# A change to a kernel

A Trainium2 kernel in Tile for eight cores. Each change is traced through the code before it is run; then its result is given, and at the end why.

## The inputs

From the reference program:

~~~python
kernel_name = 'mk_sandwich_d1_jaxref_r4_c8e2fa'
_drawn_inputs = setup_float32
def setup_float32(seed: int=0):
    np.random.seed(seed)
    _w = jnp.asarray
    def _L0_attn_setup():
        import jax, jax.numpy as jnp
        import numpy as np
        B, N, D = (2, 512, 256)
        H = 16
        HD = D // H
        ROPE_BASE = 10000.0
        def _rotate_half(t):
            t = t.reshape(*t.shape[:-1], -1, 2)
            x1, x2 = (t[..., 0], t[..., 1])
            return jnp.stack((-x2, x1), axis=-1).reshape(*t.shape[:-2], -1)
        def _apply_rope(t, cos, sin):
            return t * cos + _rotate_half(t) * sin
        key = jax.random.key(0)
        ks = jax.random.split(key, 5)
        s = 0.02
        return {'x': jax.random.normal(ks[0], (B, N, D), dtype=jnp.float32), 'qkv_w': jax.random.normal(ks[1], (3 * D, D), dtype=jnp.float32) * s, 'qkv_b': jax.random.normal(ks[2], (3 * D,), dtype=jnp.float32) * s, 'proj_w': jax.random.normal(ks[3], (D, D), dtype=jnp.float32) * s, 'proj_b': jax.random.normal(ks[4], (D,), dtype=jnp.float32) * s}
    _L0_attn_in = _L0_attn_setup()
    def _L0_ffn_setup():
        import jax, jax.numpy as jnp
        import numpy as np
        D_MODEL, D_FF, RANK = (256, 1024, 64)
        B, S = (4, 1024)
        key = jax.random.key(0)
        ks = jax.random.split(key, 7)
        return {'x': jax.random.normal(ks[0], (B, S, D_MODEL), dtype=jnp.float32), 'U1': jax.random.normal(ks[1], (D_MODEL, RANK), dtype=jnp.float32) * 0.02, 'V1': jax.random.normal(ks[2], (RANK, D_FF), dtype=jnp.float32) * 0.02, 'b1': jnp.zeros((D_FF,), dtype=jnp.float32), 'U2': jax.random.normal(ks[3], (D_FF, RANK), dtype=jnp.float32) * 0.02, 'V2': jax.random.normal(ks[4], (RANK, D_MODEL), dtype=jnp.float32) * 0.02, 'b2': jnp.zeros((D_MODEL,), dtype=jnp.float32)}
    _L0_ffn_in = _L0_ffn_setup()
    _d = {'L0_attn_x': _L0_attn_in['x'], 'L0_attn_qkv_w': _L0_attn_in['qkv_w'], 'L0_attn_qkv_b': _L0_attn_in['qkv_b'], 'L0_attn_proj_w': _L0_attn_in['proj_w'], 'L0_attn_proj_b': _L0_attn_in['proj_b'], 'L0_ffn_U1': _L0_ffn_in['U1'], 'L0_ffn_V1': _L0_ffn_in['V1'], 'L0_ffn_b1': _L0_ffn_in['b1'], 'L0_ffn_U2': _L0_ffn_in['U2'], 'L0_ffn_V2': _L0_ffn_in['V2'], 'L0_ffn_b2': _L0_ffn_in['b2']}
    _x0 = _d['L0_attn_x']
    _d['L0_attn_x'] = jax.random.normal(jax.random.fold_in(jax.random.key(0), 1), (8, 1024, 256), dtype=_x0.dtype)
    del _x0
    return _d
def setup_float32(seed=0):
    import zlib
    import numpy as np
    out = dict(_drawn_inputs(seed))
    spreads = {'L0_ffn_b1': (0.0, 0.1), 'L0_ffn_b2': (0.0, 0.1)}
    factors = {'L0_ffn_U1': 3.368, 'L0_ffn_V1': 3.797}
    for name, (base, spread) in spreads.items():
        noise = np.random.default_rng([zlib.crc32(name.encode()), seed]).standard_normal(out[name].shape)
        drawn = base * np.exp(spread * noise) if base else spread * noise
        out[name] = jnp.asarray(drawn.astype(out[name].dtype))
    for name, factor in factors.items():
        out[name] = (out[name] * factor).astype(out[name].dtype)
    return out
def setup_inputs():
    return {k: jnp.asarray(v).astype(jnp.bfloat16) for k, v in setup_float32(0).items()}
~~~

## The kernel

This version passes the check below. Parts that the changes do not touch are left out, as marked.

~~~python
import numpy as np
import concourse.bass as bass
from concourse import mybir
BF = mybir.dt.bfloat16
F32 = mybir.dt.float32
ALU = mybir.AluOpType
ACT = mybir.ActivationFunctionType
P = 128
NT = 8
D = 256
H = 16
HD = 16
EPS = 1e-5
GROUPS = [list(range(8))]
def input_shard_spec():
    return {"L0_attn_x": (("core_a", "core_b", "hbm"), None, None)}
def _tables():
    inv = 1.0 / 10000.0 ** (np.arange(0, HD, 2, dtype=np.float32) / np.float32(HD))
    fr = np.arange(NT * P, dtype=np.float32)[:, None] * inv[None, :].astype(np.float32)
    cos, sin = np.cos(fr), np.sin(fr)
    t = np.stack([np.concatenate([cos, cos], 1), np.concatenate([-sin, sin], 1)], axis=1)
    t = t.reshape(NT, P, 2, HD).transpose(1, 0, 2, 3)
    return np.ascontiguousarray(t.reshape(P, NT * 2 * HD).astype(np.float32))
XB, POOLXN = 0.5, 1.2
GP = 1.2
FILL0, FILL, WARM, FORCE = 0.6, 1500.0, 6.5, 900.0
def _block_mask():
    i = np.arange(P) // HD
    return (i[:, None] == i[None, :]).astype(np.float32)
class _Buf:
    def __init__(self, tags, make, name):
        self.tags, self.make, self.name = tags, make, name
        self.ops, self.tag, self.t = [], None, None
    def __getitem__(self, idx):
        return self.t[idx]
class _Op:
    pass
class _Graph:
    def __init__(self):
        self.ops, self.last, self.readers = [], {}, {}
        self.serial = False
        self.ext = {}
    def op(self, engs, fn, r=(), w=(), prio=0.0, lat=0.0, after=(), t0=0.0, cols=None, behind=()):
        if self.serial:
            for v in list(r) + list(w):
                if isinstance(v, _Buf) and v.t is None:
                    v.t = v.make(v.tags[0])
            fn(engs[0][0] if isinstance(engs, list) else engs[0])
            return None
        o = _Op()
        o.engs = engs if isinstance(engs, list) else [engs]
        o.fn, o.prio, o.lat, o.i = fn, prio, lat, len(self.ops)
        o.deps, o.start, o.eng = set(after), None, None
        o.bufs = []
        o.min = t0
        o.behind = list(behind)
        o.cols = o.engs[0][1] * 1150 if cols is None else cols
        for v in r:
            if v in self.last:
                o.deps.add(self.last[v])
            o.min = max(o.min, self.ext.get(v, 0.0))
            self.readers.setdefault(v, []).append(o)
        for v in w:
            if v in self.last:
                o.deps.add(self.last[v])
            for q in self.readers.get(v, []):
                if q is not o:
                    o.deps.add(q)
            self.last[v] = o
            self.readers[v] = []
        for v in list(r) + list(w):
            if isinstance(v, _Buf) and o not in v.ops:
                v.ops.append(o)
                o.bufs.append(v)
        self.ops.append(o)
        return o
    def run(self, nbufs, filler, window=0.25):
        free = {}
        alloc = {t: [] for t in nbufs}
        pend = list(self.ops)
        def buf_time(tag):
            a = alloc[tag]
            if len(a) < nbufs[tag]:
                return 0.0
            b = a[len(a) - nbufs[tag]]
            m = 0.0
            for q in b.ops:
                if q.start is None:
                    return None
                m = max(m, q.end + 0.1)
            return m
        table = [None]
        while pend:
# ... lines 94 to 109 left out
            for t, o in ready:
                for b in o.bufs:
                    if b.tag is None:
                        for tg in b.tags:
                            wait.setdefault(tg, []).append((o.prio, t))
            for strict in (True, False):
                cand = {}
                for t, o in ready:
                    tags, need = {}, {}
                    ok = True
                    for b in o.bufs:
                        if b.tag is None:
                            best = None
                            for tg in b.tags:
# ... lines 124 to 129 left out
                                else:
                                    k = len(a) + n - nbufs[tg]
                                    v = None
                                    if k < len(a) and all(q.start is not None for q in a[k].ops):
                                        v = max(q.end + 0.1 for q in a[k].ops)
                                if v is None:
                                    continue
                                if strict and tg == "S" and any(p < o.prio and tr <= max(t, v) + 0.6 for p, tr in wait[tg]):
                                    continue
                                if best is None or v < best[0]:
                                    best = (v, tg)
                            if best is None:
                                ok = False
                                break
                            need[best[1]] = need.get(best[1], 0) + 1
                            tags[b] = best[1]
                            t = max(t, best[0])
                    if not ok:
                        continue
                    for e, dur, *_ in o.engs:
                        te = t
                        for q in o.deps:
                            te = max(te, q.end + (0.1 if q.eng != e else 0.0 if e in ("pe", "none") else 0.12) + q.lat)
                        te = max(te, free.get(e, 0.0))
                        cand.setdefault(e, []).append((te, o.prio, o.i, o, dur, tags))
# ... lines 155 to 158 left out
            for e, cs in cand.items():
                t0 = min(c[0] for c in cs)
                c = min((c for c in cs if c[0] <= t0 + window), key=lambda c: (c[1], c[2]))
                if best is None or c[0] < best[1][0]:
                    best = (e, c)
# ... lines 164 to 169 left out
            tab = getattr(o, "table", None)
            if tab is not None:
                if table[0] is not None and table[0] != tab:
                    dur += 1.3
                table[0] = tab
            if e == "pe" and t > WARM:
                dur *= 0.55 if o.cols != 272 else 0.95
            o.start, o.end, o.eng = t, t + dur, e
# ... lines 178 to 181 left out
            pend.remove(o)
        pe = sorted((o for o in self.ops if o.eng == "pe"), key=lambda o: o.start)
        fills = []
        t, debt = FILL0, 0.0
        for o in pe:
            gap = max(o.start - t, 0.0)
            debt = min(debt + gap * FILL, 3000.0)
# ... lines 189 to 203 left out
def kernel(tc, ins, outs):
    nc = tc.nc
    ET = mybir.EngineType
# ... lines 207 to 213 left out
    ):
        every = [keep.tile([P, 8, D], BF, name=f"every{i}") for i in range(NT + 1)]
        again_r = nc.dram_tensor("again_r", [8, P, NT * D], BF)
# ... lines 217 to 219 left out
def _emit(tc, nc, out, ins, cst, keep, work, psum, every, again_r, cc):
    G = _Graph()
    x = ins["L0_attn_x"]
    nbufs = {"S": 3, "A": 1, "M": 1}
    def pbuf(tags, shape, dt, name):
        tags = [tags] if isinstance(tags, str) else tags
        return _Buf(tags, lambda tg: psum[tg].tile(shape, dt, name=name, tag=tg), name)
    def wbuf(shape, dt, name, n=2):
        if G.serial:
            name, n = "again_" + name, 1
        nbufs.setdefault(name, n)
        return _Buf([name], lambda tg: work.tile(shape, dt, name=name, bufs=n), name)
    x0 = keep.tile([P, D], BF, name="x0")
    x1t = keep.tile([P, D], BF, name="x1t")
    x23 = keep.tile([P, 2, D], BF, name="x23")
    x47 = keep.tile([P, 4, D], BF, name="x47")
    xt = [x0[:], x1t[:]] + [x23[:, j, :] for j in range(2)] + [x47[:, j, :] for j in range(4)]
    xk = ["x0", "x1", "x23", "x23", "x47", "x47", "x47", "x47"]
    wqk = cst.tile([P, 4, D], BF, name="wqk")
    wv = cst.tile([P, 2, D], BF, name="wv")
    biasb = cst.tile([P, 3 * D + 64], BF, name="biasb")
    tab = cst.tile([P, NT, 2, HD], F32, name="tab")
    tabb = cst.tile([P, NT, 2, HD], BF, name="tabb")
    bmf = cst.tile([P, P], F32, name="bmf")
    ebias = cst.tile([P, 1], F32, name="ebias")
    onec = cst.tile([P, P], BF, name="onec")
    unsafe_i = cst.tile([P, 1], mybir.dt.int32, name="unsafe_i")
# ... lines 247 to 259 left out
    ident = cst.tile([P, P], BF, name="ident")
    warm = cst.tile([P, 512], BF, name="warm")
    ones0 = cst.tile([P, P], BF, name="ones0")
    mhalf = cst.tile([P, 4], F32, name="mhalf")
    pads = [cst.tile([P, 2 * H, 32], BF, name=f"pad{b}") for b in range(2)]
    wT = cst.tile([P, 2, 3 * D], BF, name="wT")
    wp_nat = cst.tile([P, 2, D], BF, name="wp_nat")
    u1 = cst.tile([P, 2, 64], BF, name="u1")
    v1 = cst.tile([P, 1024], BF, name="v1")
    u2 = cst.tile([P, 8, P], BF, name="u2")
    v2 = cst.tile([P, D], BF, name="v2")
    bpu = cst.tile([P, D + 64], BF, name="bpu")
    bpb = cst.tile([P, D + 64], F32, name="bpb")
    pwu = cst.tile([P, 2, D + 64], BF, name="pwu")
    u1c = cst.tile([P, 2, 64], BF, name="u1c")
    pbc = cst.tile([P, 2, 1], BF, name="pbc")
    mean1 = cst.tile([P, P], BF, name="mean1")
    ptok = [cst.tile([P, P], BF, name=f"ptok{b}") for b in range(3)]
    e64 = cst.tile([P, 1], F32, name="e64")
    va = [keep.tile([P, H + 4, HD + 1], BF, name=f"va{j}") for j in range(NT)]
    qT = [keep.tile([P, 4, P], BF, name=f"qT{j}") for j in range(NT)]
    kT = [keep.tile([P, 4, P], BF, name=f"kT{j}") for j in range(NT)]
# ... lines 282 to 287 left out
    nc.gpsimd.memset(biasb[:, 3 * D:], 0.0)
    nc.gpsimd.memset(ones0[:], 0.0)
    nc.gpsimd.memset(ones0[0:1, :], 1.0)
    nc.gpsimd.memset(pads[0][:, H:2 * H, HD:HD + 1], 1.0)
    nc.vector.memset(pads[1][:], 0.0)
# ... lines 293 to 295 left out
    def sp(fn, w, prio, r=()):
        G.op(("sp", 0.4), lambda e: fn(), r=r, w=w, prio=prio, lat=2.3, t0=prio - 8)
    def pool(fn, dur, w, prio, r=()):
        G.op(("pool", dur), lambda e: fn(), r=r, w=w, prio=prio, t0=prio - 8)
    def late_loads():
        sp(lambda: nc.sync.dma_start(u1[:], ins["L0_ffn_U1"].rearrange("(a p) r -> p a r", p=P)), ["u1"], 13)
        sp(lambda: nc.sync.dma_start(wp_nat[:], ins["L0_attn_proj_w"].rearrange("(a p) d -> p a d", p=P)), ["wp"], 14)
        sp(lambda: nc.sync.dma_start(pbc[:], ins["L0_attn_proj_b"].rearrange("(a p one) -> p a one", p=P, one=1)), ["pbc"], 14)
        pool(lambda: nc.gpsimd.memset(mean1[:], 1.0 / D), .15, ["mean1"], 14)
        pool(lambda: nc.gpsimd.memset(bpu[:], 0.0), .4, ["bpu"], 14)
        sp(lambda: nc.sync.dma_start(bpu[0:1, 0:D], ins["L0_attn_proj_b"][:].unsqueeze(0)), ["bpu"], 15)
        for b in range(3):
            pool(lambda b=b: nc.gpsimd.memset(ptok[b][:], 0.0), .15, [f"ptok{b}"], 16 + b)
# ... lines 309 to 319 left out
    def center(t, key, prio, t0):
        st = cst.tile([P, 6], F32, name=f"cst_{key}")
        mv = cst.tile([P, 2], F32, name=f"cmv_{key}")
        def go(e):
            nc.vector.bn_stats(st[:], t)
            nc.vector.bn_aggr(mv[:], st[:])
            nc.vector.tensor_scalar(t, t, mv[:, 0:1], None, op0=ALU.subtract)
        G.op(("dve", 0.7), go, r=[key], w=[key], prio=prio, t0=t0)
    def fold_u1():
        cm = pbuf("M", [P, 64], F32, "cm_ps")
        def g1(e):
            for c in range(2):
                nc.tensor.matmul(cm[:], lhsT=mean1[:], rhs=u1[:, c, :], start=c == 0, stop=c == 1)
        G.op(("pe", 0.15), g1, r=["u1", "mean1"], w=[cm], prio=9, lat=.11)
        G.op(("dve", 0.2), lambda e: nc.vector.tensor_tensor(
            u1c[:], u1[:], cm[:].unsqueeze(1).to_broadcast([P, 2, 64]), op=ALU.subtract),
            r=["u1", cm], w=["u1c"], prio=9)
    def guard():
# ... lines 338 to 340 left out
        def gram(e):
            for a in range(4):
                col = slice(a * P, a * P + P)
                for c in range(2):
                    nc.tensor.matmul(gp[:][:, a, :], lhsT=wT[:, c, col], rhs=wT[:, c, col], start=c == 0, stop=False)
                nc.tensor.matmul(gp[:][:, a, :], lhsT=biasqk[0:1, col], rhs=biasqk[0:1, col], start=False, stop=True)
        G.op(("pe", 2.0), gram, r=["wT", "biasqk"], w=[gp], prio=GP, lat=.11)
        gm = wbuf([P, 2, P], F32, "gm", 1)
        gs = wbuf([P, 2], F32, "gs", 1)
        def sq(e):
            for a in range(2):
                nc.scalar.activation(gm[:], gp[:][:, a::2, :], ACT.Square, accum_out=gs[:][:, a:a + 1])
        G.op(("act", 0.8), sq, r=[gp], w=[gm, gs], prio=GP)
        hp = pbuf("M", [P, 2], F32, "hsum_ps")
        G.op(("pe", 0.2), lambda e: nc.tensor.matmul(hp[:], lhsT=bmf[:], rhs=gs[:], start=True, stop=True),
             r=["bmf", gs], w=[hp], prio=GP, lat=.11)
        fl = wbuf([P, 2], BF, "fl", 1)
# ... lines 358 to 360 left out
        def count(e):
            for a in range(2):
                nc.tensor.matmul(cp[:], lhsT=onec[:], rhs=fl[:][:, a:a + 1], start=a == 0, stop=a == 1)
        G.op(("pe", 0.15), count, r=[fl, "onec"], w=[cp], prio=GP, lat=.11)
        G.op(("dve", 0.12), lambda e: nc.vector.tensor_scalar(
            ebias[:], cp[:], 2.0 * P, -1e30, op0=ALU.is_lt, op1=ALU.mult), r=[cp], w=["ebias"], prio=GP)
# ... lines 367 to 371 left out
    again_o = keep.tile([P, NT, D], BF, name="again_o")
    def look(e):
        unsafe.append(nc.values_load(unsafe_i[0:1, 0:1], engines=guard_engines, min_val=0, max_val=1,
                                     skip_runtime_bounds_check_because="it is the result of a comparison"))
    def true_maxima():
        A, S = psum["A"], psum["S"]
        cmask = work.tile([P, P], F32, name="s_mask", bufs=1)
        pad = work.tile([P, H, 32], BF, name="s_pad", bufs=1)
# ... lines 380 to 383 left out
        cmaskT = work.tile([P, P], F32, name="s_maskT", bufs=1)
# ... lines 385 to 387 left out
        for i in range(NT):
            mx = work.tile([P, H], F32, name="s_mx", bufs=1)
            for h in range(H):
                r, t = h % 4, h // 4
                sc = S.tile([P, 8, P], F32, name="s_sc", tag="S")
                for kb in range(i + 1):
                    nc.tensor.matmul(sc[:, kb, :], lhsT=qT[i][32 * r:32 * r + HD, t, :],
                                     rhs=kT[kb][32 * r:32 * r + HD, t, :], start=True, stop=True)
                nc.vector.tensor_tensor(sc[:, i, :], sc[:, i, :], cmask[:], op=ALU.add)
                nc.vector.reduce_max(mx[:, h:h + 1], sc[:, 0:i + 1, :].rearrange("p a k -> p (a k)"),
                                     axis=mybir.AxisListType.X)
            for g in range(4):
                tp = A.tile([P, P], BF, name="s_back", tag="A")
                nc.tensor.transpose(tp[:], qT[i][:, g, :], ident[:])
                nc.vector.tensor_copy(pad[:, 4 * g:4 * g + 4, :], tp[:].rearrange("p (h d) -> p h d", d=32))
            nc.vector.tensor_scalar(pad[:, :, HD:HD + 1], mx[:].unsqueeze(2), -1.0, None, op0=ALU.mult)
            for g in range(4):
                tp = A.tile([P, P], BF, name="s_back", tag="A")
                nc.tensor.transpose(tp[:], pf[:, g * P:(g + 1) * P], ident[:])
                nc.vector.tensor_copy(qT[i][:, g, :], tp[:])
        G.serial = True
        for i in range(NT):
            again = wbuf([P, H, HD], BF, "at")
            again.t = again.make(None)
            for h in range(H):
                r, t = h % 4, h // 4
                sc = S.tile([P, 8, P], F32, name="s_sT", tag="S")
                for kb in range(i + 1):
                    nc.tensor.matmul(sc[:, kb, :], lhsT=kT[kb][32 * r:32 * r + 32, t, :],
                                     rhs=qT[i][32 * r:32 * r + 32, t, :], start=True, stop=True)
                nc.vector.tensor_tensor(sc[:, i, :], sc[:, i, :], cmaskT[:], op=ALU.add)
                p = work.tile([P, 8, P], BF, name="s_p", bufs=1)
                nc.scalar.activation(p[:, 0:i + 1, :], sc[:, 0:i + 1, :], ACT.Exp, scale=0.25)
                o = A.tile([P, HD + 1], F32, name="s_o", tag="A")
                for kb in range(i + 1):
                    nc.tensor.matmul(o[:], lhsT=p[:, kb, :], rhs=va[kb][:, h, :], start=kb == 0, stop=kb == i)
                rec = work.tile([P, 1], F32, name="s_rec", bufs=1)
                nc.vector.reciprocal(rec[:], o[:, HD:HD + 1])
# ... lines 426 to 436 left out
    def fold_weights(fw=0):
        wtr(wp_nat, 0, 2, "pwT", "wp", 22.0 + fw, lambda c: pwu[:, c, 0:D], False, tag="M", engs=["dve"], t0=14)
        for c in range(2):
            center(pwu[:, c, 0:D], f"pwT.{c}", 24 + fw, 14 + fw)
        pu = pbuf("M", [P, 3, 64], F32, "pu_ps")
        def g2(e):
            for m in range(2):
                for c in range(2):
                    nc.tensor.matmul(pu[:][:, m, :], lhsT=wp_nat[:, c, m * P:(m + 1) * P], rhs=u1c[:, c, :],
                                     start=c == 0, stop=c == 1)
            for c in range(2):
                nc.tensor.matmul(pu[:][0:1, 2, :], lhsT=pbc[:, c, :], rhs=u1c[:, c, :], start=c == 0, stop=c == 1)
        G.op(("pe", 0.6), g2, r=["wp", "u1c", "pbc"], w=[pu], prio=23, lat=.11)
        def g3(e):
            nc.vector.tensor_copy(pwu[:, :, D:D + 64], pu[:][:, 0:2, :])
            nc.vector.tensor_copy(bpu[0:1, D:D + 64], pu[:][0:1, 2, :])
        G.op(("dve", 0.4), g3, r=[pu, "bpu"], w=["pwuU", "bpuU"], prio=23)
        center(bpu[:, 0:D], "bpu", 24 + fw, 14 + fw)
        bb = pbuf("M", [P, D + 64], F32, "bb_ps")
        G.op(("pe", 0.3), lambda e: nc.tensor.matmul(bb[:], lhsT=ones0[:], rhs=bpu[:], start=True, stop=True),
             r=["ones0", "bpu", "bpuU"], w=[bb], prio=25, lat=.11)
        G.op(("dve", 0.4), lambda e: nc.vector.tensor_copy(bpb[:], bb[:]), r=[bb], w=["bpb"], prio=25)
        center(v2[:], "v2", 60, 24)
    def evac(engs, dst, src, r, w, prio, cols, after=()):
        opts = []
        for e in engs:
            opts.append((e, 0.07 + cols * (0.00052 if e == "dve" else 0.00083)) if e == "dve" else (e, 0.19 + cols * 0.00083))
        def go(e):
            (nc.vector.tensor_copy if e == "dve" else nc.scalar.copy)(dst(), src())
        return G.op(opts, go, r=r, w=w, prio=prio, after=after)
    def stats(srcs, reads, name, n, prio, fast=False, t0=0.0, act=False):
        st = wbuf([P, n, 6], F32, f"st{n}", 6)
        if name == "l1":
            mv = keep.tile([P, n, 2], F32, name=f"l1mv_{len(G.ops)}")
            ve = keep.tile([P, n], F32, name=f"l1ve_{len(G.ops)}")
            rr = keep.tile([P, n], F32, name=f"l1rr_{len(G.ops)}")
            km, kv, kr = f"mv{prio}", f"ve{prio}", f"rr{prio}"
        else:
            mv = km = wbuf([P, n, 2], F32, f"mv{n}", 8)
            ve = kv = wbuf([P, n], F32, f"ve{n}", 8)
            rr = kr = wbuf([P, n], F32, f"rr{n}", 8)
        if act:
            junk = wbuf([P, D], BF, "junk", 2)
            sm = keep.tile([P, 2, n], F32, name="sm")
            nm = keep.tile([P, n], F32, name="nm")
            def total(e):
                for a in range(n):
                    nc.scalar.activation(junk[:], srcs[a](), ACT.Identity, accum_out=sm[:, 0, a:a + 1])
            def mean(e):
                nc.gpsimd.tensor_scalar(nm[:], sm[:, 0, :], -1.0 / D, None, op0=ALU.mult)
                nc.gpsimd.tensor_scalar(mv[:][:, :, 0], sm[:, 0, :], 1.0 / D, None, op0=ALU.mult)
            def squares(e):
                for a in range(n):
                    nc.scalar.activation(junk[:], srcs[a](), ACT.Square, bias=nm[:, a:a + 1], accum_out=sm[:, 1, a:a + 1])
            G.op(("act", 0.4 * n), total, r=reads, w=[junk, "sm"], prio=prio, t0=t0)
            G.op(("pool", 0.4), mean, r=["sm"], w=["nm", km], prio=prio)
            G.op(("act", 0.4 * n), squares, r=reads + ["nm"], w=[junk, "sq"], prio=prio)
            G.op(("pool", 0.2), lambda e: nc.gpsimd.tensor_scalar(
                mv[:][:, :, 1], sm[:, 1, :], 1.0 / D, None, op0=ALU.mult), r=["sq"], w=[km], prio=prio)
        else:
            for a in range(n):
                def go(e, a=a):
                    nc.vector.bn_stats(st[:][:, a, :], srcs[a]())
                    nc.vector.bn_aggr(mv[:][:, a, :], st[:][:, a, :])
                    if fast:
                        nc.vector.tensor_scalar(ve[:], mv[:][:, :, 1], EPS, None, op0=ALU.add)
                G.op(("dve", 0.53 + .2 * fast), go, r=reads + [st, km] * (a > 0), w=([st, km] + [kv] * fast) * (a == 0) + [f"{id(mv)}.{a}"], prio=prio, t0=t0)
            G.op(("none", 0.0), lambda e: None, r=[f"{id(mv)}.{a}" for a in range(n)], w=[km] + [kv] * fast, prio=prio)
        def rs(e):
            if not fast:
                nc.gpsimd.tensor_scalar(ve[:], mv[:][:, :, 1], EPS, None, op0=ALU.add)
            nc.gpsimd.tensor_tensor(rr[:], ve[:], mhalf[:, 0:n], op=ALU.pow)
        G.op(("pool", 0.85 + 0.15 * (n - 1) - .25 * fast), rs, r=[km] + [kv] * fast, w=[kr] + [kv] * (not fast), prio=prio)
        return mv, ve, rr, km, kv, kr
    def transpose_to(srcs, reads, n, tags, name, dst, wkeys, prio, engs):
        ps = pbuf(tags, [P, 2, n, P], BF, f"T_ps{n}")
        def go(e):
            for a in range(n):
                s = srcs[a]()
                for c in range(2):
                    nc.tensor.transpose(ps[:][:, c, a, :], s[:, c * P:(c + 1) * P], ident[:])
        G.op(("pe", 0.21 * n), go, r=list(reads) + ["ident"], w=[ps], prio=prio, lat=.11)
        evac(engs, lambda: dst[:], lambda: ps[:], [ps], wkeys, prio + .1, 256 * n)
    T0, TS = 10.5, 1.83
    slots = [(i, d) for i in range(NT) for d in range(i + 1)]
    first = {i: slots.index((i, 0)) for i in range(NT)}
    def tslot(n):
        return T0 + TS * n
    xnk, ve1, s2, kprep, r1s, sds = {}, {}, {}, {}, {}, {}
    def prep(js, tags, engs, halves=False, fast=False, early=False, t0=0.0):
        n = len(js)
        prio = tslot(first[js[0]]) - (9.5 if js[0] < 2 else 8.2 if js[0] == 2 else 13)
        mv, ve, rr, km, kv, kr = stats([lambda j=j: xt[j] for j in js], [xk[j] for j in js], "l1", n, prio, fast, t0, js[0] == 2)
        xn = keep.tile([P, n, D], BF, name=f"xn_{js[0]}")
        kx = f"xn_{js[0]}"
        def ap(e):
            for a, j in enumerate(js):
                (nc.vector if e == "dve" else nc.gpsimd).tensor_scalar(xn[:, a, :], xt[j], mv[:][:, a, 0:1], rr[:][:, a:a + 1],
                                        op0=ALU.subtract, op1=ALU.mult)
        G.op([("dve", 0.27 * n, 0.0 if fast else XB), ("pool", POOLXN * n)], ap, r=[km, kr] + [xk[j] for j in js], w=[kx], prio=prio + .5)
        sd = keep.tile([P, n], F32, name=f"sd_{js[0]}")
        s2t = keep.tile([P, n], F32, name=f"s2_{js[0]}")
        def sdgo(e):
            nc.gpsimd.tensor_tensor(sd[:], ve[:], rr[:], op=ALU.mult)
            nc.gpsimd.tensor_scalar(s2t[:], sd[:], 2.0 / D, None, op0=ALU.mult)
        G.op(("pool", 0.35), sdgo, r=[kv, kr], w=[f"sd_{js[0]}"], prio=prio + 9, t0=8)
        xnT = wbuf([P, 2, n, P], BF, f"xnT{n}", 2)
        transpose_to([lambda a=a: xn[:, a, :] for a in range(n)], [kx], n, tags, "xnT", xnT, [xnT], prio + 1, engs)
        for a, j in enumerate(js):
            for c0, c1 in ([(D, 2 * D), (0, D)] if halves else [(0, 2 * D)]):
                w, h0, hn = c1 - c0, c0 // HD, (c1 - c0) // HD
                pr = tslot(first[j]) - (9.5 if j < 2 else 11 if j < 4 else 9.5) + (.1 if halves and c0 == 0 else 0)
                qk = pbuf(tags, [P, w], F32, f"qk_ps{w}")
                def mm(e, a=a, qk=qk, c0=c0, c1=c1):
                    for c in range(2):
                        nc.tensor.matmul(qk[:], lhsT=xnT[:][:, c, a, :], rhs=wT[:, c, c0:c1], start=c == 0,
                                         stop=c == 1 and not early)
                    if early:
                        nc.tensor.matmul(qk[:], lhsT=ones0[:], rhs=biasqk[:, c0:c1], start=False, stop=True)
                G.op(("pe", 0.0017 * w * (1.5 if early else 1)), mm, r=[xnT, "wT", "ones0"] + ["biasqk"] * early, w=[qk], prio=pr, lat=.11)
                qb = wbuf([P, w], BF, f"qb{w}", 2)
                if early:
                    evac(engs, lambda qb=qb: qb[:], lambda qk=qk: qk[:], [qk], [qb], pr + .2, w * 2)
                else:
                    G.op(("dve", 0.07 + .00105 * w), lambda e, qb=qb, qk=qk, c0=c0, c1=c1: nc.vector.tensor_tensor(
                        qb[:], qk[:], biasqk[:, c0:c1], op=ALU.add), r=[qk, "biasqk"], w=[qb], prio=pr + .2)
                t1 = wbuf([P, w], BF, f"t1_{w}", 2)
                t2 = wbuf([P, w], BF, f"t2_{w}", 2)
                pad = pads[j % 2]
                pks = [f"pad{j % 2}{x}" for x in (("k",) if c0 else (("q",) if w == D else ("q", "k")))]
                def r1(e, j=j, qb=qb, t1=t1, hn=hn):
                    nc.vector.tensor_tensor(
                        t1[:].rearrange("p (h d) -> p h d", d=HD), qb[:].rearrange("p (h d) -> p h d", d=HD),
                        tabb[:, j, 0, :].unsqueeze(1).to_broadcast([P, hn, HD]), op=ALU.mult)
                G.op(("dve", 0.07 + .00053 * w), r1, r=[qb, "tabb"], w=[t1], prio=pr + .4)
                def r2(e, j=j, qb=qb, t2=t2, hn=hn):
                    (nc.vector if e == "dve" else nc.gpsimd).tensor_tensor(
                        t2[:].rearrange("p (h a d) -> p h a d", a=2, d=8),
                        qb[:].rearrange("p (h a d) -> p h a d", a=2, d=8)[:, :, ::-1, :],
                        tabb[:, j, 1, :].rearrange("p (a d) -> p a d", d=8).unsqueeze(1).to_broadcast([P, hn, 2, 8]),
                        op=ALU.mult)
                G.op(("dve", 0.07 + .00053 * w) if w == D else [("dve", 0.34, XB / 2), ("pool", 1.11)], r2, r=[qb, "tabb"], w=[t2], prio=pr + .4)
                def r3(e, t1=t1, t2=t2, pad=pad, j=j, h0=h0, hn=hn):
                    (nc.vector if e == "dve" else nc.gpsimd).tensor_tensor(
                        pad[:, h0:h0 + hn, 0:HD], t1[:].rearrange("p (h d) -> p h d", d=HD),
                        t2[:].rearrange("p (h d) -> p h d", d=HD), op=ALU.add)
                G.op(("dve", 0.07 + .00053 * w) if w == D else [("dve", 0.34, XB), ("pool", 1.1)], r3,
                     r=[t1, t2], w=pks, prio=pr + .5)
                ng = w // 64
                tp = pbuf(tags, [P, ng, P], BF, f"qkT_ps{ng}")
                def tr(e, tp=tp, pad=pad, h0=h0, ng=ng):
                    pf = pad[:].rearrange("p h d -> p (h d)")
                    for g in range(ng):
                        nc.tensor.transpose(tp[:][:, g, :], pf[:, h0 * 32 + g * P:h0 * 32 + (g + 1) * P], ident[:])
                G.op(("pe", 0.11 * ng), tr, r=pks + ["ident"], w=[tp], prio=pr + .6, lat=.11)
                if w == 2 * D:
                    evac(engs, lambda j=j: kT[j][:], lambda tp=tp: tp[:][:, 4:8, :], [tp], [f"kT{j}"], pr + .7, 512)
                dst, kd = (kT, "kT") if c0 else (qT, "qT")
                evac(engs, lambda j=j, dst=dst: dst[j][:], lambda tp=tp: tp[:][:, 0:4, :], [tp], [f"{kd}{j}"], pr + .7, 512)
        for a, j in enumerate(js):
            vp = pbuf(tags, [P, D + 64], F32, "v_ps")
            def vm(e, a=a, vp=vp):
                for c in range(2):
                    nc.tensor.matmul(vp[:][:, 0:D], lhsT=xnT[:][:, c, a, :], rhs=wT[:, c, 512:768], start=c == 0,
                                     stop=c == 1 and not early)
                if early:
                    nc.tensor.matmul(vp[:][:, 0:D], lhsT=ones0[:], rhs=biasb[:, 512:768], start=False, stop=True)
                for c in range(2):
                    nc.tensor.matmul(vp[:][:, D:D + 64], lhsT=xnT[:][:, c, a, :], rhs=u1c[:, c, :], start=c == 0, stop=c == 1)
            pr = tslot(first[j]) - 1
            G.op(("pe", 0.55 + .21 * early), vm, r=[xnT, "wTv", "u1c", "biasb", "ones0"], w=[vp], prio=pr, lat=.11)
            def vg(e, j=j, vp=vp):
                d, v = va[j][:, :, 0:HD], vp[:].rearrange("p (h d) -> p h d", d=HD)
                if e == "act":
                    nc.scalar.copy(d, v)
                elif early:
                    nc.vector.tensor_copy(d, v)
                else:
                    nc.vector.tensor_tensor(d, v, biasb[:, 512:].rearrange("p (h d) -> p h d", d=HD), op=ALU.add)
            G.op([("dve", 0.4), ("act", .5)] if early else ("dve", 0.4), vg, r=[vp, "biasb"], w=[f"va{j}"], prio=pr + .1)
            xnk[j], ve1[j], s2[j], kprep[j] = xn[:, a, :], ve[:][:, a:a + 1], s2t[:, a:a + 1], f"sd_{js[0]}"
            r1s[j], sds[j] = rr[:][:, a:a + 1], sd[:, a:a + 1]
    exp_ops, s_ops = {}, {}
    def attention(n, avb, after_s=(), after_e=()):
# ... lines 621 to 623 left out
        def sc(e):
            for s, (t, kb) in enumerate(blocks):
                for r in range(4):
                    nc.tensor.matmul(
                        sts[r // 2][:][:, r % 2, s, :],
                        lhsT=kT[kb][32 * r:32 * r + 32, t, :], rhs=qT[i][32 * r:32 * r + 32, t, :],
                        start=True, stop=True)
        kbs = sorted(set(kb for _, kb in blocks))
        s_ops[n] = G.op(("pe", 0.55), sc, r=[f"qT{i}"] + [f"kT{kb}" for kb in kbs], w=sts,
                        prio=tslot(n) - 3, lat=.11, after=after_s, cols=512)
        pts = []
        for a in range(2):
            p = wbuf([P, 2, 4, P], BF, "PT", 14)
            def ex(e, a=a, p=p):
                if i < 2:
                    nc.scalar.activation(p[:], sts[a][:], ACT.Exp, scale=0.25, bias=ebias[:])
                else:
                    nc.scalar.activation(p[:], sts[a][:], ACT.Exp, scale=0.25)
# ... lines 642 to 651 left out
                        def mk(e, p=p, s=s):
                            nc.gpsimd.affine_select(
                                p[:][:, :, s, :], p[:][:, :, s, :], pattern=[[0, 2], [1, P]],
                                compare_op=ALU.is_ge, fill=0.0, base=0, channel_multiplier=-1)
                        G.op(("pool", 0.36), mk, r=[p], w=[p], prio=tslot(n) + 1)
            pts.append(p)
        def avm(e):
            fill["tile"], fill["begun"], fill["off"] = i, True, d == i
            for s, (t, kb) in enumerate(blocks):
                for r in range(4):
                    h = 4 * t + r
                    nc.tensor.matmul(
                        avb[:][:, h * (HD + 1):(h + 1) * (HD + 1)], lhsT=pts[r // 2][:][:, r % 2, s, :], rhs=va[kb][:, h, :],
                        start=d == 0 and s == 0 and r == 0, stop=kb == max(i - 1, 0), skip_group_check=True)
        G.op(("pe", 0.45), avm, r=pts + [f"va{kb}" for kb in kbs], w=[avb], prio=tslot(n) + 2, lat=.11, cols=272)
    fill = {"tile": 0, "begun": False, "off": False, "free": 0.0}
    def filler(now):
        if fill["off"] or now < fill["free"]:
            return
        b = avs[fill["tile"]]
        if b.t is None:
            b.t = b.make("A")
        nc.tensor.matmul(b.t[:, 272:512], lhsT=warm[:, 0:P], rhs=warm[:, 0:240], start=not fill["begun"], stop=True,
                         skip_group_check=True)
    at = {}
    def norm(i, avb, prio):
        rec = wbuf([P, H], F32, "rec", 2)
        t = wbuf([P, H, HD], BF, "at", 5)
        def go(e):
            av = avb[:][:, 0:H * (HD + 1)].rearrange("p (h d) -> p h d", d=HD + 1)
            fill["tile"], fill["begun"], fill["off"], fill["free"] = i + 1, False, False, o.end + 0.25
            nc.vector.tensor_scalar(rec[:], av[:, :, HD], 1e-31, None, op0=ALU.max)
            nc.vector.reciprocal(rec[:], rec[:])
            nc.vector.tensor_tensor(t[:], av[:, :, 0:HD], rec[:].unsqueeze(2).to_broadcast([P, H, HD]), op=ALU.mult)
        o = G.op(("dve", 0.8), go, r=[avb], w=[rec, t], prio=prio)
        at[i] = t
    x1c, pT = {}, {}
    def back(tiles, prio, tags, engs, direct=False):
        n = len(tiles)
        aT = wbuf([P, 2, n, P], BF, f"aT{n}", 2)
        transpose_to([lambda i=i: at[i][:].rearrange("p h d -> p (h d)") for i in tiles], [at[i] for i in tiles],
                     n, tags, "aT", aT, [aT], prio, engs)
        for a, i in enumerate(tiles):
            back1(i, aT, a, prio + .3 + .2 * a, tags, engs, direct)
    def back1(i, aT, a, prio, tags, engs, direct):
        y = pbuf(tags, [P, D + 64], F32, "y_ps")
        def pj(e):
            for c in range(2):
                nc.tensor.matmul(y[:], lhsT=aT[:][:, c, a, :], rhs=pwu[:, c, :], start=c == 0, stop=c == 1 and not direct)
            if direct:
                nc.tensor.matmul(y[:], lhsT=ones0[:], rhs=bpu[:], start=False, stop=True)
        G.op(("pe", 0.55 + .27 * direct), pj, r=[aT, "pwT.0", "pwT.1", "pwuU", "bpu", "bpuU", "ones0"], w=[y],
             prio=prio, lat=.11)
        if direct:
            src = y
        else:
            src = wbuf([P, D + 64], F32, "ys", 3)
            G.op(("dve", 0.4), lambda e: nc.vector.tensor_tensor(src[:], y[:], bpb[:], op=ALU.add),
                 r=[y, "bpb"], w=[src], prio=prio + .2)
        mv, ve, rr, km, kv, kr = stats([lambda: src[:][:, 0:D]], [src], "l2", 1, prio + .3, direct)
        junk = wbuf([P, D], BF, "junk", 2)
        cov = wbuf([P, 1], F32, "cov", 4)
        G.op(("dve", 0.45), lambda e: nc.vector.scalar_tensor_tensor(
            junk[:], xnk[i], s2[i], src[:][:, 0:D], op0=ALU.mult, op1=ALU.mult, accum_out=cov[:]),
            r=[src, kprep[i]], w=[junk, cov], prio=prio + .4)
        tt = wbuf([P, 2], F32, "tt", 4)
        r2 = wbuf([P, 1], F32, "r2", 4)
        def vgo(e):
            nc.gpsimd.tensor_scalar(tt[:][:, 0:1], mv[:][:, 0, 1:2], rr[:], cov[:], op0=ALU.mult, op1=ALU.add)
            nc.gpsimd.tensor_scalar(tt[:][:, 1:2], tt[:][:, 0:1], rr[:], ve1[i], op0=ALU.mult, op1=ALU.add)
            nc.gpsimd.tensor_tensor(r2[:], tt[:][:, 1:2], mhalf[:, 0:1], op=ALU.pow)
        def vdve(e):
            nc.vector.tensor_scalar(tt[:][:, 0:1], mv[:][:, 0, 1:2], rr[:], cov[:], op0=ALU.mult, op1=ALU.add)
            nc.vector.tensor_scalar(tt[:][:, 1:2], tt[:][:, 0:1], rr[:], ve1[i], op0=ALU.mult, op1=ALU.add)
        if direct:
            G.op(("dve", 0.34), vdve, r=[km, kr, cov], w=[tt], prio=prio + .5)
            G.op(("pool", 0.51), lambda e: nc.gpsimd.tensor_tensor(r2[:], tt[:][:, 1:2], mhalf[:, 0:1], op=ALU.pow),
                 r=[tt], w=[r2], prio=prio + .5)
        else:
            G.op(("pool", 1.35), vgo, r=[km, kr, cov], w=[tt, r2], prio=prio + .5)
        p1 = wbuf([P, 64], F32, "p1", 3)
        rq = wbuf([P, 2], F32, "rq", 4)
        G.op(("pool", 0.15), lambda e: nc.gpsimd.tensor_tensor(rq[:][:, 0:1], rr[:], r1s[i], op=ALU.mult),
             r=[kr, kprep[i]], w=[rq], prio=prio + .45)
        G.op(("dve", 0.2), lambda e: nc.vector.scalar_tensor_tensor(
            p1[:].rearrange("p (h d) -> p h d", d=HD), src[:][:, D:D + 64].rearrange("p (h d) -> p h d", d=HD),
            rq[:][:, 0:1], va[i][:, H:H + 4, 0:HD], op0=ALU.mult, op1=ALU.add),
            r=[src, rq, f"va{i}"], w=[p1], prio=prio + .7)
        x1 = x1c[i] if G.serial else keep.tile([P, D], F32, name=f"x1_{i}")
        G.op(("dve", 0.38), lambda e: nc.vector.scalar_tensor_tensor(
            x1[:], src[:][:, 0:D], rr[:], xt[i], op0=ALU.mult, op1=ALU.add), r=[src, kr], w=[f"x1_{i}"], prio=201 if direct else prio + 1.0)
        pk = ptok[i % 3]
        G.op(("dve", 0.22), lambda e: nc.vector.tensor_scalar(
            pk[:, 0:64], p1[:], r2[:], sds[i], op0=ALU.mult, op1=ALU.mult), r=[p1, r2, kprep[i]], w=[f"ptok{i % 3}"], prio=prio + .8)
        pp = pbuf(tags, [P, P], BF, "pT_ps")
        G.op(("pe", 0.11), lambda e: nc.tensor.transpose(pp[:], pk[:], ident[:]), r=[f"ptok{i % 3}"], w=[pp],
             prio=prio + .8, lat=.11)
        t = pT[i] if G.serial else keep.tile([P, P], BF, name=f"pT{i}")
        evac(engs, lambda: t[:], lambda: pp[:], [pp], [f"pT{i}"], prio + .8, 128)
        x1c[i], pT[i] = x1, t
    hgs = {}
    def hidden(tiles, prio, after_pe=(), after_act=(), parts=1):
# ... lines 754 to 757 left out
        for b in range(parts):
            hg = hgs[tiles[0]][b] if G.serial else wbuf([P, nf, n, P], BF, f"hg{n}_{parts}", 3)
            hgp.append(hg)
            for a, i in enumerate(tiles):
                hp = pbuf("S", [P, nf, P], F32, f"h_ps{nf}")
                def hm(e, i=i, hp=hp, b=b):
                    for f in range(nf):
                        nc.tensor.matmul(hp[:][:, f, :], lhsT=v1[:, (b * nf + f) * P:(b * nf + f + 1) * P], rhs=pT[i][:],
                                         start=True, stop=True)
                lp = G.op(("pe", 0.11 * nf), hm, r=[f"pT{i}", "v1", "v1b"], w=[hp], prio=prio, lat=.11, after=after_pe)
                def ge(e, a=a, hp=hp, hg=hg):
                    nc.scalar.activation(hg[:][:, :, a, :], hp[:], ACT.Gelu_apprx_tanh)
                la = G.op(("act", 0.05 + .107 * nf), ge, r=[hp], w=[hg], prio=prio - 20, after=after_act)
                if not G.serial:
                    la.table = "gelu"
        hgs[tiles[0]] = hgp
        return lp, la
    def ffn(tiles, prio, tags):
        n = len(tiles)
# ... lines 777 to 779 left out
        for b, hg in enumerate(hgp):
            def qm(e, b=b, hg=hg):
                for f in range(nf):
                    g = b * nf + f
                    nc.tensor.matmul(q[:], lhsT=u2[:, g, :], rhs=hg[:][:, f, :, :], start=g == 0, stop=g == 7)
            G.op(("pe", 0.11 * n * nf), qm, r=[hg, "u2"], w=[q], prio=prio, lat=.11)
        qs = wbuf([P, n, P], BF, f"qs{n}", 2)
        G.op(("dve", 0.12 + 0.135 * n), lambda e: nc.vector.tensor_scalar(qs[:], q[:], e64[:], None, op0=ALU.add),
             r=[q, "e64"], w=[qs], prio=prio + .3)
        z = pbuf(tags, [P, n, D], F32, f"z_ps{n}")
        def zm(e):
            for a in range(n):
                nc.tensor.matmul(z[:][:, a, :], lhsT=qs[:][:, a, :], rhs=v2[:], start=True, stop=True)
        G.op(("pe", 0.21 * n), zm, r=[qs, "v2"], w=[z], prio=prio + .4, lat=.11)
        if n == 1:
            src = z
        else:
            src = wbuf([P, n, D], F32, "zs", 2)
            G.op(("dve", 0.07 + .267 * n), lambda e: nc.vector.tensor_copy(src[:], z[:]), r=[z], w=[src], prio=prio + .5)
        mv, ve, rr, km, kv, kr = stats([lambda a=a: src[:][:, a, :] for a in range(n)], [src], "l4", n, prio + .6, n == 1)
        for a, i in enumerate(tiles):
            o = again_o[:, i, :] if G.serial else keep.tile([P, D], BF, name=f"o{i}")
            G.op(("dve", 0.4), lambda e, a=a, i=i, o=o: nc.vector.scalar_tensor_tensor(
                o[:], src[:][:, a, :], rr[:][:, a:a + 1], x1c[i][:], op0=ALU.mult, op1=ALU.add),
                r=[src, kr, f"x1_{i}"], w=[f"o{i}"], prio=prio + .8 + a * .1)
            if G.serial:
# ... lines 806 to 809 left out
    def send(i, o):
        half = P // 2
        parts = [(i, slice(0, P))] if i < NT - 1 else [(i, slice(0, half)), (i + 1, slice(half, P))]
        n = [cc.remote_dma_broadcast_einops(every[k][rows], o[rows], remote_sem=cc.sems[k], repeat="R p f -> S p R f")
             for k, rows in parts]
        for (k, rows), inc in zip(parts, n):
            cc.wait_inc(cc.sems[k], inc, acquire=[every[k][rows]])
            nc.sync.dma_start(out.rearrange("r (i p) d -> i p r d", p=P)[i][rows], every[k][rows])
    def unperm(t):
        return t.rearrange("p (h d a) -> p h a d", d=8, a=2)
    biasqk = cst.tile([P, 512], BF, name="biasqk")
    G.op(("dve", 0.3), lambda e: nc.vector.tensor_copy(tabb[:], tab[:]), r=["tab"], w=["tabb"], prio=5)
    G.op(("dve", 0.5), lambda e: nc.vector.tensor_copy(
        biasqk[:].rearrange("p (h a d) -> p h a d", a=2, d=8), unperm(biasb[:, 0:512])),
        r=["biasb"], w=["biasqk"], prio=5)
    def wtr(src, n0, n1, key, skey, prio, dst, permute, tag="S", engs=("act", "dve"), t0=0.0):
        for c in range(2):
            ps = pbuf(tag, [P, n1 - n0, P], BF, f"w_ps{n1 - n0}")
            def go(e, c=c, ps=ps):
                for a in range(n1 - n0):
                    nc.tensor.transpose(ps[:][:, a, :], src[:, a, c * P:(c + 1) * P], ident[:])
            G.op(("pe", 0.1 * (n1 - n0)), go, r=[skey, "ident"], w=[ps], prio=prio, lat=.11, t0=t0)
            def ev(e, c=c, ps=ps):
                s = ps[:].rearrange("p a q -> p (a q)")
                d = dst(c)
                if permute:
                    s = unperm(s)
                    d = d.rearrange("p (h a d) -> p h a d", a=2, d=8)
                (nc.vector.tensor_copy if e == "dve" else nc.scalar.copy)(d, s)
# ... lines 839 to 841 left out
    late_loads()
    wtr(wqk, 0, 4, "wT", "wqk", 1.0, lambda c: wT[:, c, 0:512], True)
    wtr(wv, 0, 2, "wTv", "wv", 4.0, lambda c: wT[:, c, 512:768], False)
    both = ["act", "dve"]
    guard()
    fold_u1()
    prep([0], ["S", "M"], both, True, True)
    prep([1], ["S", "M"], both, early=True)
    for b in range(2):
        G.op(("pool", 0.15), lambda e, b=b: nc.gpsimd.tensor_copy(
# ... lines 852 to 854 left out
    MID = 24
    GROUPED = ([0, 1], [2, 3], [4], [5], [6], [7])
    for j in (2, 4, 6):
        prep([j, j + 1], ["S", "M"] if j == 2 else ["M"], both if j == 2 else ["dve"], early=j == 2,
             t0=tslot(first[j]) - (10 if j == 4 else 30) if j > 2 else 0)
    lp = la = None
    for n, (i, d) in enumerate(slots):
# ... lines 862 to 865 left out
        if d == i:
# ... lines 867 to 871 left out
            elif i == 7:
                back([7], -8, ["S", "M"], both, True)
        if n == MID:
            for m in GROUPED[0:4]:
# ... lines 876 to 888 left out
~~~

## The check

Each version is built for the chip and then run in the instruction-level simulator with its race detector on. The run must end, and the outputs must be finite and agree with the reference within bounds. A version can fail by a data race, a semaphore race, a deadlock, NaN or inf, wrong values, a read of memory that it has not written, or a refusal by the build. The simulator fills memory that was never written with NaN and refuses most reads of bytes that still belong to an earlier tile. Tile gives a tile its slot at its first write; tiles of one tag take their slots in the order in which the code first writes them, while other ready work may be reordered; a deadlock over slots is found when the kernel is built.

## Change 1, to the kernel above

~~~diff
--- before.py
+++ after.py
@@ -498,11 +498,14 @@
                 def go(e, a=a):
                     nc.vector.bn_stats(st[:][:, a, :], srcs[a]())
                     nc.vector.bn_aggr(mv[:][:, a, :], st[:][:, a, :])
-                    if fast:
+                    if fast and name == "l1":
                         nc.vector.tensor_scalar(ve[:], mv[:][:, :, 1], EPS, None, op0=ALU.add)
-                G.op(("dve", 0.53 + .2 * fast), go, r=reads + [st, km] * (a > 0), w=([st, km] + [kv] * fast) * (a == 0) + [f"{id(mv)}.{a}"], prio=prio, t0=t0)
+                G.op(("dve", 0.53 + .2 * (fast and name == "l1")), go, r=reads + [st, km] * (a > 0), w=([st, km] + [kv] * fast) * (a == 0) + [f"{id(mv)}.{a}"], prio=prio, t0=t0)
             G.op(("none", 0.0), lambda e: None, r=[f"{id(mv)}.{a}" for a in range(n)], w=[km] + [kv] * fast, prio=prio)
         def rs(e):
+            if fast and name != "l1":
+                nc.gpsimd.tensor_scalar(rr[:], mv[:][:, :, 1], EPS, -0.5, op0=ALU.add, op1=ALU.pow)
+                return
             if not fast:
                 nc.gpsimd.tensor_scalar(ve[:], mv[:][:, :, 1], EPS, None, op0=ALU.add)
             nc.gpsimd.tensor_tensor(rr[:], ve[:], mhalf[:, 0:n], op=ALU.pow)
@@ -696,11 +699,11 @@
     def back1(i, aT, a, prio, tags, engs, direct):
         y = pbuf(tags, [P, D + 64], F32, "y_ps")
         def pj(e):
+            if direct:
+                nc.tensor.matmul(y[:], lhsT=ones0[:], rhs=bpu[:], start=True, stop=False)
             for c in range(2):
-                nc.tensor.matmul(y[:], lhsT=aT[:][:, c, a, :], rhs=pwu[:, c, :], start=c == 0, stop=c == 1 and not direct)
-            if direct:
-                nc.tensor.matmul(y[:], lhsT=ones0[:], rhs=bpu[:], start=False, stop=True)
-        G.op(("pe", 0.55 + .27 * direct), pj, r=[aT, "pwT.0", "pwT.1", "pwuU", "bpu", "bpuU", "ones0"], w=[y],
+                nc.tensor.matmul(y[:], lhsT=aT[:][:, c, a, :], rhs=pwu[:, c, :], start=c == 0 and not direct, stop=c == 1)
+        G.op(("pe", 0.55), pj, r=[aT, "pwT.0", "pwT.1", "pwuU", "bpu", "bpuU", "ones0"], w=[y],
              prio=prio, lat=.11)
         if direct:
             src = y
~~~

### Trace

1. The diff by hunk.
   - `go` in `stats`: the write of `ve[:]` is limited to `fast and name == "l1"`, and the modelled DVE duration follows.
   - `rs` in `stats`: for `fast` and not `l1`, one GpSimd `tensor_scalar` writes `rr[:]` from `mv[:][:, :, 1]` with `EPS` add and `-0.5` pow, then returns. The SBUF tags involved are `mv1`, `ve1`, `rr1`.
   - `pj` in `back1`: the bias matmul moves ahead of the two weight matmuls, and the `start`/`stop` flags move with it. It touches PSUM tile `y`, tags `S`/`M`, and `ones0`, `bpu`, `aT`, `pwu`.
   - The PE duration for direct tiles goes from 0.82 to 0.55.

2. Which calls take the new path? There are three kinds of call.
   - `prep` passes "l1" with its own `fast`; `prep([0], ["S", "M"], both, True, True)` sets it. The condition is true there, so `ve` is still written, and the new branch in `rs` is skipped.
   - `back1` passes "l2" with `fast = direct`; `back([7], -8, ["S", "M"], both, True)` reaches it.
   - `ffn` passes "l4" with `fast = n == 1`.
   
   The new branch therefore serves only n = 1, with `rr` [P,1] and `mv` [P,1,2].

3. Does anything still read the `ve` that is no longer written? In `back1`, `mv, ve, rr, km, kv, kr` is unpacked. `vdve` reads `mv[:][:, 0, 1:2]`, `rr[:]`, `cov[:]` and `ve1[i]`. That last name comes from `ve1[j] = ve[:][:, a:a + 1]` in `prep`, the l1 tile, which is still written. `vgo` reads the same names. `sdgo` also reads `ve`, but it is inside `prep`. In `ffn` the printed consumer reads `rr[:][:, a:a + 1]` and `x1c[i]`, never `ve`. No printed instruction reads the unwritten bytes.

4. The key `kv` still appears: `w=([st, km] + [kv] * fast) * (a == 0)`, the "none" op writes it, and `rs` lists it in `r`. For l2 and l4, `kv` is the `_Buf` itself, so the host graph still reserves a `ve1` entry out of 8 and may call `tile()`. In serial mode `v.t = v.make(v.tags[0])` certainly makes `again_ve1`.
   
   Could a tile without a write block the tag? A slot is given at the first write, and this tile has none, so it takes no slot and no later `ve1` tile waits for it. The host model only counts one more holder than exists, which is conservative. How the builder treats the release of a tile without accessors is not shown.

5. Is the order of `rr` sound? For l2, a = 0: `bn_stats` writes `st`, `bn_aggr` writes `mv`, and the "none" op carries the keys. `rs` is emitted after these because it has `km` in `r`. The real wait from DVE to GpSimd is Tile's, from the read of `mv`. `vdve` and the `rq` op name `kr` and come after the write of `rr`. Tile traces that write itself, so no wait is lost.

6. The value. The old path gave `ve = var + EPS`, then `rr = pow(ve, mhalf)`. The new one gives `(var + EPS) pow -0.5` in a single instruction. `mhalf` is set in left-out lines, but its use as an exponent and its name fit -0.5. `op0` is applied before `op1`, as in `mean * rr + cov` in `vgo`. With variance at least 0 the base is at least 1e-5, so the result is at most about 316: no NaN.

7. Is the operand form legal? The destination and source are F32 in SBUF, so the rule that GpSimd cannot touch PSUM is met, even for `direct` and n = 1, where `src` is in PSUM: only `bn_stats` on DVE reads that. GpSimd already runs a two-op `tensor_scalar` in `vgo`, and already runs `ALU.pow` in `tensor_tensor`. The combination `tensor_scalar` with `op1=ALU.pow` and an immediate does not occur elsewhere in the printed lines. The Trainium skill does not say which ALU operations that instruction takes on GpSimd. This remains open as a residual risk of refusal.

8. The accumulation flags in `pj`, direct case. The bias matmul has `start=True, stop=False`; c = 0 has `start=c == 0 and not direct` = False, stop False; c = 1 has start False, stop True. One start, one stop, in that order. `y` is 320 fp32 = 1280 bytes, inside one 2048-byte bank. Each matmul writes all 320 columns on 128 partitions. By the Trainium skill's PSUM page, the first clears the written bits of the bank and overwrites, and later ones accumulate where the bit is set. All bits are set by the bias matmul, so both later ones add.
   
   Non-direct case: c = 0 has start True, c = 1 has stop True, as before.

9. Are the operands of the moved matmul ready? `ones0` is memset early, with only row 0 set to 1. `bpu` is zeroed, and row 0 is filled by DMA and by `g3`, then centred. The op's `r` still lists "bpu", "bpuU" and "ones0", so all writers are emitted before. Contracted with `ones0`, row 0 of `bpu` is added to every partition: the same sum in another fp32 order, a rounding-level change.

10. Can the earlier first write of `y` cause a slot cycle? `y` may now take its slot before `aT` is evacuated. Take tile 7: `T_ps1` is written first, then `evac` copies it to `aT1`, then `pj` runs. The bias matmul comes after the transposes in code, so if both use `S`, `T_ps1` still has its slot first. The evacuation needs no PSUM slot; it needs an `aT1` slot, whose earlier holder is released by an earlier `pj`. None of these waits for `y`. If `y` must wait for `T_ps1`'s slot, the evacuation still proceeds without `y`. No cycle arises.

11. Can `y` share its bank with an open group? Two live PSUM tiles never share a bank, and the filler writes only into the `avs` tile under tag `A`. The moved `start` clears bits of the `y` bank only. PE writes land in issue order by the PSUM page, so the three matmuls need no extra wait, and the DVE readers wait on Tile's tracking of all writers.

12. The shorter durations alter the host's ordering. `cols` defaults to 1150 times the duration and so alters `fills`, whose loop is partly left out. Emission still respects `deps`, and Tile adds the waits, so a different order changes timing rather than data.

13. Weighing. The flags, values, readers and slots all close. The riskiest new access is the GpSimd `tensor_scalar` with `ALU.pow`, supported by the existing `ALU.pow` and the existing two-op form on that engine rather than by a printed identical line. Next is the unwritten `ve1` tile, closed by the absence of readers in step 3. The forecast is a pass, with a build refusal as the main alternative.

Verdict before the run: it passes the check (chance of passing: 76 in 100).

### Result

The version was refused by the build.

~~~text
AssertionError: tensor_scalar on nc.gpsimd: op0=add and op1=pow must each be one of bypass, add, subtract, mult, max, min, is_equal, is_gt, is_ge, is_le, is_lt, the Pool engine's TENSOR_SCALAR op set (neuron-cc: NCC_IXCG966 "Instruction engine check failed (Pool)"; a bit-vector op pair is a Vector-engine-only form there, NCC_IBIR766). not_equal and the bit-vector ops run on nc.vector.tensor_scalar; divide, pow, mod and abs_max on neither engine's tensor_scalar
~~~

## Trying a fix

The message refuses a `tensor_scalar` on `nc.gpsimd` with op0=add and op1=pow: pow is outside the Pool set for that instruction. The only such printed line is the new branch of `rs`, `rr[:], mv[:][:, :, 1], EPS, -0.5`, which the build reaches for "l2" with `direct` and for "l4" with n = 1. Step 7 left this form open, since the existing Pool pow is a `tensor_tensor`. The message rules out pow in the Vector `tensor_scalar` too, so a change of engine cannot help. A repair must add `EPS` and take the power in two Pool instructions, with the add still off DVE. The `not fast` path already does this and lists `kv` as written by `rs`. Limiting `fast` to "l1" once inside `stats` selects that path, its keys and its duration together. No other printed `tensor_scalar` uses pow.

~~~diff
--- before.py
+++ after.py
@@ -466,4 +466,5 @@
         return G.op(opts, go, r=r, w=w, prio=prio, after=after)
     def stats(srcs, reads, name, n, prio, fast=False, t0=0.0, act=False):
+        fast = fast and name == "l1"
         st = wbuf([P, n, 6], F32, f"st{n}", 6)
         if name == "l1":
@@ -504,7 +505,4 @@
             G.op(("none", 0.0), lambda e: None, r=[f"{id(mv)}.{a}" for a in range(n)], w=[km] + [kv] * fast, prio=prio)
         def rs(e):
-            if fast and name != "l1":
-                nc.gpsimd.tensor_scalar(rr[:], mv[:][:, :, 1], EPS, -0.5, op0=ALU.add, op1=ALU.pow)
-                return
             if not fast:
                 nc.gpsimd.tensor_scalar(ve[:], mv[:][:, :, 1], EPS, None, op0=ALU.add)
~~~

For "l2" and "l4", `rs` now writes `ve` by a Pool add and `rr` by the `tensor_tensor` pow with `mhalf`, both forms that passed before. `kv` is then written by `rs` alone, so no `ve1` tile stays unwritten. The "l1" calls are unchanged. What remains is a different host order from the changed durations, and the moved bias matmul in `pj`; its flags close, so a pass is likely. Chance of passing: 88 in 100.

The patched version passed the check.

The patched version passed, in the simulator and not on a chip. The patch cures the fault for the check. It gives up the single fused instruction but keeps the add off DVE. "A repair must add `EPS` and take the power in two Pool instructions" is too strong: before the change DVE added `EPS` in `go` for these calls, another place for it, at the cost of that aim.

## Why change 1 failed

The deciding rule is that each op of a GpSimd `tensor_scalar` must belong to that instruction's own op set; it comes from the build's message alone. Before the change these lines were protected because `EPS` was added by a separate `tensor_scalar` into `ve`, and the power was taken by a `tensor_tensor` with the exponent held in `mhalf`.

On a chip. The build refuses this version, so no program exists and nothing reaches a chip.

The trace in hindsight. Step 13 went wrong. Step 7 had noted, truly, that `tensor_scalar` with `op1=ALU.pow` has no printed precedent, and had left a refusal open; step 13 then counted the line as "supported by the existing `ALU.pow` and the existing two-op form on that engine". That joins two facts about different instructions. The two-op `tensor_scalar` lines in `vgo` use only mult and add, while the pow lines in `rs`, in `vgo` and in the `direct` branch of `back1` are all `tensor_tensor`.

The printed code held a hint: the kernel before the change keeps `mhalf` and spends a separate add and a `ve` tile where one `tensor_scalar` would have served. That suggests that the fused form was unavailable, though it does not prove it.

Step 6 checked the arithmetic of a form that cannot be built. It also misnamed the first operand in `vgo`: `mv[:][:, 0, 1:2]` is the variance, not the mean, which does not affect the order of `op0` and `op1`. In step 7, "only `bn_stats` on DVE reads that" holds inside `stats` alone: the `scalar_tensor_tensor` lines in `back1` and `ffn` read the same `src`. They too run on DVE, so no GpSimd instruction there reads PSUM. The closings of the matmul reorder in steps 8 to 11 agree with the pass of the patched version, which leaves `pj` as the change made it.

To carry over. When a change fuses two operations into one `tensor_scalar` on GpSimd, check each op against that instruction's own op set; pow accepted in `tensor_tensor` on the same engine does not make it legal in `tensor_scalar`.
